# A change to a kernel

A Trainium2 kernel in Tile for eight cores. Each change is traced through the code before it is run; then its result is given, and at the end why.

## The inputs

From the reference program:

~~~python
kernel_name = 'mk_adaln_d1_jaxref_r4_bf691c'
~~~

The reference program's inputs, by name, type and shape, before any split over the cores:

~~~text
L0_attn_x: bfloat16 [8, 1024, 256]
L0_attn_ln_w: bfloat16 [256]
L0_attn_ln_b: bfloat16 [256]
L0_attn_in_proj_w: bfloat16 [256, 1312]
L0_attn_conv_w: bfloat16 [768, 4]
L0_attn_conv_b: bfloat16 [768]
L0_attn_dt_bias: bfloat16 [32]
L0_attn_A_log: bfloat16 [32]
L0_attn_D_skip: bfloat16 [32]
L0_attn_rms_w: bfloat16 [512]
L0_attn_out_proj_w: bfloat16 [512, 256]
L0_attn_mlp_w1: bfloat16 [256, 1024]
L0_attn_mlp_b1: bfloat16 [1024]
L0_attn_mlp_w2: bfloat16 [1024, 256]
L0_attn_mlp_b2: bfloat16 [256]
L0_ffn_w1_w: bfloat16 [1024, 256]
L0_ffn_w1_s: bfloat16 [1024]
L0_ffn_w2_w: bfloat16 [1024, 256]
L0_ffn_w2_s: bfloat16 [1024]
L0_ffn_h1_w: bfloat16 [1024, 1024]
L0_ffn_h1_s: bfloat16 [1024]
L0_ffn_h2_w: bfloat16 [1024, 1024]
L0_ffn_h2_s: bfloat16 [1024]
L0_ffn_w3_w: bfloat16 [256, 1024]
L0_ffn_w3_s: bfloat16 [256]
L0_c: bfloat16 [8, 256]
L0_wmod: bfloat16 [256, 1536]
~~~

## The kernel

This version passes the check below.

~~~python
import numpy as np
import ml_dtypes
from concourse import mybir
BF = mybir.dt.bfloat16
F32 = mybir.dt.float32
ACT = mybir.ActivationFunctionType
OP = mybir.AluOpType
G8 = [list(range(8))]
ALL = ("core_a", "core_b", "hbm")
BLK = (1, 2, 2, 2, 1)
NB = len(BLK)
TI = tuple(sum(BLK[:b]) for b in range(NB))
def input_shard_spec():
    return {
        "L0_attn_x": (ALL, None, None),
        "L0_c": (ALL, None),
        "L0_ffn_w1_w": (ALL, None),
        "L0_ffn_w2_w": (ALL, None),
        "L0_ffn_h1_w": (ALL, None),
        "L0_ffn_h2_w": (ALL, None),
        "L0_ffn_w3_w": (ALL, None),
    }
def _consts():
    k = np.arange(128)
    kk, ii = k[:, None], k[None, :]
    half = (kk // 64) == (ii // 64)
    ident = kk == ii
    tri64 = (kk <= ii) & half
    after = kk > ii
    ones = np.ones((128, 128), bool)
    first = np.broadcast_to(kk < 64, (128, 128))
    after1 = (kk > ii) & (kk < 64)
    ind = np.repeat(kk % 8 == np.arange(8)[None, :], 128, axis=1)
    gm = (kk % 64) <= np.arange(64)[None, :]
    c16 = np.concatenate([np.asarray(a, np.float32) for a in
                          (ident, tri64, after, ones, first, after1, ind, gm)], axis=1)
    s = (k // 8) % 4
    negb = -(s % 2).astype(np.float32)
    mv = (s < 2).astype(np.float32)
    c32 = np.stack([negb, mv, 1 - mv, mv - 1, mv], axis=1).astype(np.float32)
    return c16.astype(ml_dtypes.bfloat16), c32
def kernel(tc, ins, outs):
    nc = tc.nc
    out = outs[0]
    x_d = ins["L0_attn_x"]
    cst = tc.alloc_tile_pool(name="cst", bufs=1)
    wk = tc.alloc_tile_pool(name="wk", bufs=2)
    wk1 = tc.alloc_tile_pool(name="wk1", bufs=1)
    pd = tc.alloc_tile_pool(name="pd", bufs=2, space=_psum())
    pf = tc.alloc_tile_pool(name="pf", bufs=3, space=_psum())
    ps = tc.alloc_tile_pool(name="ps", bufs=3, space=_psum())
    def T(shape, dt, name, tag=None):
        return cst.tile(shape, dt, name=name, tag=tag or name)
    def bc(ap, axis, n):
        a = ap.unsqueeze(axis)
        shp = list(a.shape)
        shp[axis] = n
        return a.to_broadcast(shp)
    xs = T([128, 8, 256], BF, "xs")
    xv = x_d[0].rearrange("(i p) d -> p i d", p=128)
    nc.sync.dma_start(xs[:, 0:1, :], xv[:, 0:1, :])
    crow = T([128, 2], BF, "crow")
    nc.scalar.dma_start(crow[:], ins["L0_c"][:, :].rearrange("o (k p) -> p (o k)", p=128))
    wmod = T([128, 2, 1536], BF, "wmod", "x1")
    wmv = ins["L0_wmod"][:, :].rearrange("(k p) n -> p k n", p=128)
    nc.sync.dma_start(wmod[:, :, 0:512], wmv[:, :, 0:512])
    c16n, c32n = _consts()
    c16_d = nc.inline_tensor(c16n, name="c16_const")
    c32_d = nc.inline_tensor(c32n, name="c32_const")
    c16 = T([128, 1856], BF, "c16")
    c32 = T([128, 5], F32, "c32")
    nc.scalar.dma_start(c16[:, 0:768], c16_d[:, 0:768])
    ident = c16[:, 0:128]
    tri64, after, ones, first, after1 = (c16[:, 128 * j:128 * j + 128] for j in range(1, 6))
    ind = c16[:, 768:1792].rearrange("p (h i) -> p h i", h=8)
    gm = c16[:, 1792:1856]
    R_LW, R_LB, R_CB, R_RMS, R_B1, R_S1, R_S2, R_H1, R_H2, R_S3, R_B2 = 0, 2, 4, 10, 14, 22, 30, 38, 46, 54, 56
    nrow = 58
    rows = T([64, 128], BF, "rows")
    def rowload(eng, key, r0, n):
        eng.dma_start(rows[r0:r0 + n, :], ins[key][:].rearrange("(r c) -> r c", c=128))
    def rowb(key, n, name, eng):
        t = T([128, n], BF, name)
        eng.dma_start(t[:], ins[key][:].unsqueeze(0).to_broadcast([128, n]))
        return t
    w_in = T([128, 2, 1312], BF, "w_in")
    w_iv = ins["L0_attn_in_proj_w"][:, :].rearrange("(k p) n -> p k n", p=128)
    nc.sync.dma_start(w_in[:, :, 512:1312], w_iv[:, :, 512:1312])
    rowload(nc.gpsimd, "L0_attn_ln_w", R_LW, 2)
    rowload(nc.gpsimd, "L0_attn_ln_b", R_LB, 2)
    rowload(nc.gpsimd, "L0_attn_conv_b", R_CB, 6)
    dtb = rowb("L0_attn_dt_bias", 32, "dtb", nc.gpsimd)
    alog = rowb("L0_attn_A_log", 32, "alog", nc.gpsimd)
    cwr = T([6, 128, 4], BF, "cwr")
    nc.sync.dma_start(cwr[:], ins["L0_attn_conv_w"][:, :].rearrange("(r c) k -> r c k", c=128))
    nat = T([128, 2, 1024], BF, "nat", "x2")
    nat1 = wk1.tile([128, 2, 256], BF, name="nat1", tag="g2")
    nat3 = wk1.tile([32, 1024], BF, name="nat3", tag="hg")
    nc.sync.dma_start(nat1[:, 0, :], ins["L0_ffn_w1_w"][:, :])
    nc.sync.dma_start(nat1[:, 1, :], ins["L0_ffn_w2_w"][:, :])
    nc.sync.dma_start(nat[:, 0, :], ins["L0_ffn_h1_w"][:, :])
    nc.sync.dma_start(nat[:, 1, :], ins["L0_ffn_h2_w"][:, :])
    nc.sync.dma_start(nat3[:], ins["L0_ffn_w3_w"][:, :])
    nc.sync.dma_start(xs[:, 1:3, :], xv[:, 1:3, :])
    nc.sync.dma_start(c16[:, 768:1856], c16_d[:, 768:1856])
    nc.sync.dma_start(c32[:], c32_d[:, :])
    nc.sync.dma_start(w_in[:, :, 0:512], w_iv[:, :, 0:512])
    dsk = T([4, 8], BF, "dsk")
    nc.sync.dma_start(dsk[:], ins["L0_attn_D_skip"][:].rearrange("(r c) -> r c", c=8))
    rowload(nc.sync, "L0_attn_rms_w", R_RMS, 4)
    for key, r0 in (("L0_attn_mlp_b1", R_B1), ("L0_ffn_w1_s", R_S1),
                    ("L0_ffn_w2_s", R_S2), ("L0_ffn_h1_s", R_H1), ("L0_ffn_h2_s", R_H2)):
        rowload(nc.sync, key, r0, 8)
    rowload(nc.sync, "L0_ffn_w3_s", R_S3, 2)
    rowload(nc.sync, "L0_attn_mlp_b2", R_B2, 2)
    nc.sync.dma_start(wmod[:, :, 512:1536], wmv[:, :, 512:1536])
    wo = T([128, 4, 256], BF, "wo")
    nc.sync.dma_start(wo[:], ins["L0_attn_out_proj_w"][:, :].rearrange("(k p) n -> p k n", p=128))
    m1 = T([128, 2, 1024], BF, "m1")
    nc.sync.dma_start(m1[:], ins["L0_attn_mlp_w1"][:, :].rearrange("(k p) n -> p k n", p=128))
    m2 = T([128, 8, 256], BF, "m2")
    nc.sync.dma_start(m2[:], ins["L0_attn_mlp_w2"][:, :].rearrange("(k p) n -> p k n", p=128))
    nc.sync.dma_start(xs[:, 3:8, :], xv[:, 3:8, :])
    cols = T([128, 64], F32, "cols")
    kcol = T([128, 32], F32, "kcol")
    modb = T([128, 3, 256], BF, "modb")
    gw = T([128, 256], F32, "gw")
    gab2 = T([128, 256], BF, "gab2")
    mcol = T([128, 8], F32, "mcol")
    hres = T([128, 8, 256], BF, "hres")
    xn1 = T([128, 8, 256], BF, "xn1")
    XT = T([128, 2, 1024], BF, "XT")
    dtv = T([128, 8, 32], F32, "dtv")
    dah = T([128, 8, 4, 4, 8], BF, "dah")
    dal = T([128, 8, 4, 4, 8], BF, "dal")
    S = T([128, 512], BF, "S")
    dD = T([128, 4, 128], BF, "dD")
    dC = T([128, 6, 4, 128], BF, "dC")
    Ar = T([128, 32], F32, "Ar")
    cT = T([128, 2], BF, "cT")
    cB = T([128, 2, 128], BF, "cB")
    xpad = []
    for i in range(2):
        t = T([128, 16, 96], BF, f"xpad{i}")
        nc.vector.memset(t[:], 0.0)
        xpad.append(t)
    nh = T([128, 2], F32, "nh")
    nc.vector.memset(nh[:], -0.5)
    def rstd_of(mv, n, name):
        r = wk.tile([128, 2], F32, name=name + "r")
        v = wk.tile([128, 2], F32, name=name + "v")
        nc.gpsimd.tensor_scalar(v[:, 0:n], mv, 1e-5, None, op0=OP.add)
        nc.gpsimd.tensor_tensor(r[:, 0:n], v[:, 0:n], nh[:, 0:n], op=OP.pow)
        return r
    def ln_stats(src, n, name):
        st = wk.tile([128, 2, 6], F32, name=name + "st")
        mv = wk.tile([128, 2, 2], F32, name=name + "mv")
        for i in range(n):
            nc.vector.bn_stats(st[:, i, :], src[:, i, :])
            nc.vector.bn_aggr(mv[:, i, :], st[:, i, :])
        return mv, rstd_of(mv[:, 0:n, 1], n, name)
    def ln_apply(dst, src, n, stats):
        mv, r = stats
        for i in range(n):
            nc.vector.tensor_scalar(dst[:, i, :], src[:, i, :], mv[:, i, 0:1], r[:, i:i + 1],
                                    op0=OP.subtract, op1=OP.mult)
    def layernorm(dst, src, n, name):
        ln_apply(dst, src, n, ln_stats(src, n, name))
    def to_channels(dst, src, n, scale, bias, act=False):
        for k in range(2):
            tp = ps.tile([128, 2, 128], BF, name="tp", tag="sm")
            for i in range(n):
                nc.tensor.transpose(tp[:, i, :], src[:, i, 128 * k:128 * k + 128], ident)
            tv = tp[:, 0:n, :].rearrange("p a b -> p (a b)")
            if act:
                nc.scalar.activation(dst(k), tv, ACT.Identity, scale=scale(k), bias=bias(k))
            else:
                nc.vector.tensor_scalar(dst(k), tv, scale(k), bias(k), op0=OP.mult, op1=OP.add)
    def tap(m, k):
        return kcol[:, 8 + 6 * k + m:9 + 6 * k + m]
    def lnw(k):
        return cols[:, R_LW + k:R_LW + k + 1]
    def lnb(k):
        return cols[:, R_LB + k:R_LB + k + 1]
    def mod_rows(j):
        mp = pf.tile([128, 2, 256], F32, name="mp", tag="ff")
        for kt in range(2):
            nc.tensor.matmul(mp[:].rearrange("p a b -> p (a b)"), lhsT=cB[:, kt, :],
                             rhs=wmod[:, kt, 512 * j:512 * j + 512], start=kt == 0, stop=kt == 1)
        return mp
    def prep0():
        nc.scalar.activation(cT[:], crow[:], ACT.Silu)
        nc.vector.tensor_copy(cB[:], bc(cT[:], 2, 128))
        return mod_rows(0)
    def prep1():
        rps = ps.tile([128, 64], BF, name="rps", tag="sm")
        nc.tensor.transpose(rps[:, 0:10], rows[0:10, :], ident[0:10, 0:10])
        nc.vector.tensor_copy(cols[:, 0:10], rps[:, 0:10])
        kps = ps.tile([128, 64], BF, name="kps", tag="sm")
        for k in range(4):
            nc.tensor.transpose(kps[:, 8 + 6 * k:14 + 6 * k], cwr[:, :, k], ident[0:6, 0:6])
        nc.vector.tensor_copy(kcol[:, 8:32], kps[:, 8:32])
    def taps(ms, put):
        for m in ms:
            for k in range(4):
                put(dC[:, m, k, :], ident, tap(m, k))
    def on_act(o, i, sc):
        nc.scalar.activation(o, i, ACT.Copy, scale=sc)
    def on_dve(o, i, sc):
        nc.vector.tensor_scalar(o, i, sc, None, op0=OP.mult)
    def on_pool(o, i, sc):
        nc.gpsimd.tensor_scalar(o, i, sc, None, op0=OP.mult)
    def prep2():
        rps = ps.tile([128, 64], BF, name="rps", tag="sm")
        nc.tensor.transpose(rps[:, 0:nrow], rows[0:nrow, :], ident[0:nrow, 0:nrow])
        nc.scalar.copy(cols[:, 10:nrow], rps[:, 10:nrow])
        dsk16 = T([4, 8, 16], BF, "dsk16")
        nc.gpsimd.tensor_copy(dsk16[:], bc(dsk[:], 2, 16))
        kps = ps.tile([128, 64], BF, name="kps", tag="sm")
        nc.tensor.transpose(kps[:, 0:4], dsk16[:].rearrange("p a b -> p (a b)"), ident[0:4, 0:4])
        nc.scalar.copy(kcol[:, 0:4], kps[:, 0:4])
        for t in range(4):
            on_act(dD[:, t, :], ident, kcol[:, t:t + 1])
    def prep3():
        mc = ps.tile([128, 4, 2], F32, name="mc", tag="sm")
        for j in range(8):
            for kt in range(2):
                nc.tensor.matmul(mc[:, j // 2, j % 2:j % 2 + 1], lhsT=wmod[:, kt, 512 + 128 * j:640 + 128 * j],
                                 rhs=cT[:, kt:kt + 1], start=kt == 0, stop=kt == 1)
        ms4 = T([128, 4, 2], F32, "ms4")
        nc.scalar.copy(ms4[:], mc[:])
        ve = nc.gpsimd
        ve.tensor_copy(mcol[:, 0:4:2], ms4[:, 1, :])
        ve.tensor_scalar(mcol[:, 4:8:2], ms4[:, 2, :], 1.0, None, op0=OP.add)
        ga, gb = ms4[:, 0:4:3, :], T([128, 2, 2], F32, "gates")
        mg = T([128, 2, 2], F32, "mg")
        ve.tensor_scalar(mg[:], ga, 0.25, -0.25, op0=OP.max, op1=OP.add)
        sg = T([128, 2, 2], F32, "sg")
        ve.tensor_scalar(sg[:], ga, -0.25, None, op0=OP.min)
        ve.tensor_tensor(mg[:], mg[:], sg[:], op=OP.add)
        ve.tensor_scalar(sg[:], ga, 0.0, 0.5, op0=OP.is_ge, op1=OP.mult)
        ve.tensor_tensor(gb[:], mg[:], sg[:], op=OP.add)
        gv = T([128, 4, 2], F32, "gv")
        gh = T([128, 2], BF, "gh")
        ve.tensor_copy(gv[:, 0, :], gb[:, 0, :])
        ve.tensor_tensor(gv[:, 1, :], gb[:, 0, :], cols[:, R_B2:R_B2 + 2], op=OP.mult)
        ve.tensor_tensor(gv[:, 2, :], gb[:, 1, :], cols[:, R_S3:R_S3 + 2], op=OP.mult)
        ve.tensor_copy(gh[:], gv[:, 2, :])
        ve.tensor_tensor(gv[:, 3, :], gv[:, 2, :], gh[:], op=OP.subtract)
        yield
        dg = wk1.tile([128, 4, 2, 128], BF, name="dg", tag="a")
        for v in range(4):
            for k in range(2):
                on_act(dg[:, v, k, :], ident, gv[:, v, k:k + 1])
        br = pf.tile([128, 2, 256], F32, name="br", tag="ff")
        bw = pf.tile([128, 256], F32, name="bw", tag="ff")
        for v in range(2):
            nc.tensor.matmul(br[:, v, :], lhsT=ones, rhs=dg[:, v, :, :].rearrange("p a b -> p (a b)"), start=True, stop=True)
        for v in range(2, 4):
            nc.tensor.matmul(bw[:], lhsT=ones, rhs=dg[:, v, :, :].rearrange("p a b -> p (a b)"), start=v == 2, stop=v == 3)
        nc.scalar.copy(modb[:, 2, :], br[:, 0, :])
        nc.scalar.copy(gab2[:], br[:, 1, :])
        nc.scalar.copy(gw[:], bw[:])
        yield
    mineA = wk1.tile([128, 2, 2, 128], BF, name="mineA", tag="a")
    mineB = T([128, 2, 8, 128], BF, "mineB", "x3")
    mineC = T([128, 8, 32], BF, "mineC")
    gA = T([128, 8, 512], BF, "gA")
    gB1 = T([128, 8, 1024], BF, "gB1")
    gB2 = T([128, 8, 1024], BF, "gB2")
    gC = T([128, 8, 256], BF, "gC")
    def gather(*pairs):
        with tc.collective(replica_groups=G8, shared_outs=[d[:] for d, _ in pairs], sems=len(pairs)) as cc:
            for (dst, src), recv in zip(pairs, cc.sems):
                cc.remote_dma_broadcast_einops(dst[:], src, remote_sem=recv, repeat="R p f -> S p R f")
            for (dst, src), recv in zip(pairs, cc.sems):
                cc.wait_inc(recv, 16, acquire=[dst[:]])
    def weights():
        ta = pf.tile([128, 4, 128], BF, name="ta", tag="ff")
        for w in range(2):
            for k in range(2):
                nc.tensor.transpose(ta[:, 2 * w + k, :], nat1[:, w, 128 * k:128 * k + 128], ident)
        nc.scalar.copy(mineA[:].rearrange("p a b c -> p (a b) c"), ta[:])
        yield
        for w in range(2):
            tb = pf.tile([128, 8, 128], BF, name="tb", tag="ff")
            for k in range(8):
                nc.tensor.transpose(tb[:, k, :], nat[:, w, 128 * k:128 * k + 128], ident)
            nc.scalar.copy(mineB[:, w, :, :], tb[:])
            yield
        tcp = pf.tile([128, 8, 32], BF, name="tcp", tag="ff")
        for k in range(8):
            nc.tensor.transpose(tcp[:, k, :], nat3[:, 128 * k:128 * k + 128], ident[0:32, 0:32])
        nc.scalar.copy(mineC[:], tcp[:])
        gather((gA, mineA[:].rearrange("p a b c -> p (a b c)")),
               (gB1, mineB[:, 0, :, :].rearrange("p b c -> p (b c)")),
               (gB2, mineB[:, 1, :, :].rearrange("p b c -> p (b c)")),
               (gC, mineC[:].rearrange("p b c -> p (b c)")))
    def A1(mt, kt):
        return gA[:, mt, 128 * kt:128 * kt + 128]
    def A2(mt, kt):
        return gA[:, mt, 256 + 128 * kt:256 + 128 * kt + 128]
    w3r = gC[:].rearrange("p r (k o) -> p k r o", k=8)
    EX = [dict() for _ in range(NB)]
    def norms(b):
        n, i0 = BLK[b], TI[b]
        hn = wk.tile([128, 2, 256], BF, name="hn")
        st = ln_stats(xs[:, i0:i0 + n, :], n, "la")
        yield
        ln_apply(hn, xs[:, i0:i0 + n, :], n, st)
        mp = EX[b].pop("mp", None)
        if mp is not None:
            nc.vector.scalar_tensor_tensor(hn[:, 0, :], mp[:, 1, :], 1.0, hn[:, 0, :], op0=OP.add, op1=OP.mult)
            nc.vector.tensor_tensor(hres[:, 0, :], hn[:, 0, :], mp[:, 0, :], op=OP.add)
        else:
            ve = nc.gpsimd if b in (1, 3) else nc.vector
            ve.tensor_tensor(hn[:, 0:n], hn[:, 0:n], bc(modb[:, 1, :], 1, n), op=OP.mult)
            ve.tensor_tensor(hres[:, i0:i0 + n, :], hn[:, 0:n], bc(modb[:, 0, :], 1, n), op=OP.add)
        hm = wk.tile([128, 2, 256], BF, name="hm")
        st = ln_stats(hres[:, i0:i0 + n, :], n, "lb")
        yield
        ln_apply(hm, hres[:, i0:i0 + n, :], n, st)
        if b == 1:
            yield
        to_channels(lambda k: XT[:, k, 128 * i0:128 * (i0 + n)], hm, n, lnw, lnb, act=b in (2, 3))
        if b == 1:
            yield
        dps = ps.tile([128, 2, 32], F32, name="dps", tag="sm")
        for i in range(n):
            for k in range(2):
                nc.tensor.matmul(dps[:, i, :], lhsT=XT[:, k, 128 * (i0 + i):128 * (i0 + i) + 128],
                                 rhs=w_in[:, k, 1280:1312], start=k == 0, stop=k == 1)
        nc.vector.tensor_tensor(dtv[:, i0:i0 + n, :], dps[:, 0:n], bc(dtb[:], 1, n), op=OP.add)
        yield
    def softplus(i0, i1):
        n = i1 - i0
        nc.scalar.activation(dtv[:, i0:i1, :], dtv[:, i0:i1, :], ACT.Softplus)
        ve = nc.gpsimd
        da = wk1.tile([128, 2, 32], F32, name="da")
        ve.tensor_tensor(da[:, 0:n], dtv[:, i0:i1, :], bc(Ar[:], 1, n), op=OP.mult)
        ve.tensor_scalar(da[:, 0:n], da[:, 0:n], -87.0, None, op0=OP.max)
        for i in range(n):
            dav = bc(da[:, i, :].rearrange("p (r q) -> p r q", q=8), 2, 4)
            ve.tensor_copy(dah[:, i0 + i], dav)
            ve.tensor_tensor(dal[:, i0 + i], dav, dah[:, i0 + i], op=OP.subtract)
    def pre(b):
        n, i0 = BLK[b], TI[b]
        cs = ps.tile([128, 2, 128], F32, name="cs", tag="sm")
        for i in range(n):
            nc.tensor.matmul(cs[:, i, :], lhsT=dah[:, i0 + i].rearrange("p r s q -> p (r s q)"), rhs=tri64,
                             start=True, stop=False)
            nc.tensor.matmul(cs[:, i, :], lhsT=dal[:, i0 + i].rearrange("p r s q -> p (r s q)"), rhs=tri64,
                             start=False, stop=True)
        chi = wk1.tile([128, 2, 128], BF, name="chi")
        nc.vector.tensor_copy(chi[:, 0:n], cs[:, 0:n])
        W = wk1.tile([128, 2, 128], BF, name="W")
        nc.vector.scalar_tensor_tensor(W[:, 0:n], chi[:, 0:n], c32[:, 0:1], cs[:, 0:n], op0=OP.mult, op1=OP.add)
        LT = wk.tile([128, 2, 128], BF, name="LT")
        nc.vector.tensor_scalar(LT[:, 0:n], W[:, 0:n], c32[:, 3:4], c32[:, 4:5], op0=OP.mult, op1=OP.add)
        V = wk1.tile([128, 2, 128], BF, name="V")
        nc.vector.tensor_scalar(V[:, 0:n], W[:, 0:n], c32[:, 1:2], c32[:, 2:3], op0=OP.mult, op1=OP.add)
        Rr = []
        for i in range(n):
            R = wk.tile([128, 8, 128], BF, name="Rr")
            nc.vector.tensor_tensor(R[:], bc(V[:, i, :], 1, 8), ind, op=OP.mult)
            Rr.append(R)
        EX[b].update(LT=LT, Rr=Rr)
    def exps(b):
        n, i0 = BLK[b], TI[b]
        e = EX[b]
        LT = e["LT"]
        cu = ps.tile([128, 2, 5, 32], F32, name="cu", tag="sm")
        for j, lw in enumerate((tri64, after, ones, first, after1)):
            for src, st in ((dah, True), (dal, False)):
                nc.tensor.matmul(cu[:, 0:n, j, :].rearrange("p n (r q) -> p n r q", q=8), lhsT=lw,
                                 rhs=src[:, i0:i0 + n, :, 0, :], start=st, stop=not st)
        ed = wk.tile([128, 2, 5, 32], F32, name="ed")
        nc.scalar.activation(ed[:, 0:n].rearrange("p n a b -> p (n a b)"),
                             cu[:, 0:n].rearrange("p n a b -> p (n a b)"), ACT.Exp)
        e["ed"] = ed
        e["MT"] = [[] for _ in range(n)]
        yield
        for i in range(n):
            for r in range(0, 4, 2):
                MT = wk.tile([128, 16, 64], BF, name="MT", bufs=4)
                df = [pd.tile([128, 512], F32, name=f"df{rr}", tag="diff") for rr in range(2)]
                for rr in range(2):
                    q0 = 32 * (r + rr)
                    for jh in range(2):
                        nc.tensor.matmul(
                            df[rr][64 * jh:64 * jh + 64, :], lhsT=LT[q0:q0 + 32, i, 64 * jh:64 * jh + 64],
                            rhs=e["Rr"][i][q0:q0 + 32, :, 64 * jh:64 * jh + 64],
                            start=True, stop=True, tile_position=(q0, 64 * jh))
                for rr in range(2):
                    nc.scalar.activation(MT[:, 8 * rr:8 * rr + 8, :].rearrange("p h i -> p (h i)"), df[rr][:], ACT.Exp)
                e["MT"][i].append(MT)
                yield
    def clamp(b, only=None):
        for i in range(BLK[b]) if only is None else (only,):
            for MT in EX[b]["MT"][i]:
                nc.vector.tensor_scalar(MT[:], MT[:], 1.0, None, op0=OP.min)
    def inproj(b):
        n, i0 = BLK[b], TI[b]
        tb = 128 * n
        xpre = wk.tile([128, 6, 4 + 256], BF, name="xpre")
        if b == 0:
            nc.vector.memset(xpre[:, :, 0:4], 0.0)
        else:
            pt = 128 * BLK[b - 1]
            nc.gpsimd.tensor_copy(xpre[:, :, 0:4], EX[b - 1]["xpre"][:, :, pt:pt + 4])
        EX[b]["xpre"] = xpre
        for m in (4, 0, 2):
            mmp = pf.tile([128, 2, 256], F32, name="mmp", tag="ff")
            for j in range(2):
                for k in range(2):
                    nc.tensor.matmul(mmp[:, j, 0:tb], lhsT=w_in[:, k, 512 + 128 * (m + j):640 + 128 * (m + j)],
                                     rhs=XT[:, k, 128 * i0:128 * i0 + tb], start=k == 0, stop=k == 1)
            nc.scalar.copy(xpre[:, m:m + 2, 4:4 + tb], mmp[:, :, 0:tb])
            yield
    def conv(b):
        n, i0 = BLK[b], TI[b]
        tb = 128 * n
        e = EX[b]
        xpre = e["xpre"]
        xc = wk.tile([128, 6, 256], BF, name="xc")
        zs = wk.tile([128, 4, 256], BF, name="zs")
        e["xc"], e["zs"] = xc, zs
        for m in (4, 0, 2):
            cp = pf.tile([128, 2, 256], F32, name="mmp", tag="ff")
            for j in range(2):
                for k in range(4):
                    nc.tensor.matmul(cp[:, j, 0:tb], lhsT=dC[:, m + j, k, :], rhs=xpre[:, m + j, 1 + k:1 + k + tb],
                                     start=k == 0, stop=k == 3)
            for j in range(2):
                nc.scalar.activation(xc[:, m + j, 0:tb], cp[:, j, 0:tb], ACT.Silu,
                                     bias=cols[:, R_CB + m + j:R_CB + m + j + 1])
            yield
        for m in range(0, 4, 2):
            mmp = pf.tile([128, 2, 256], F32, name="mmp", tag="ff")
            for j in range(2):
                for k in range(2):
                    nc.tensor.matmul(mmp[:, j, 0:tb], lhsT=w_in[:, k, 128 * (m + j):128 + 128 * (m + j)],
                                     rhs=XT[:, k, 128 * i0:128 * i0 + tb], start=k == 0, stop=k == 1)
            nc.scalar.activation(zs[:, m:m + 2, 0:tb], mmp[:, :, 0:tb], ACT.Silu)
            yield
    def scan_a(b, i):
        e = EX[b]
        xc = e["xc"]
        if True:
            c = TI[b] + i
            t0 = 128 * i
            hs = [slice(t0, t0 + 64), slice(t0 + 64, t0 + 128)]
            xp = ps.tile([128, 5, 128], BF, name="xp", tag="sm")
            for t in range(4):
                nc.tensor.transpose(xp[:, t, :], xc[:, t, t0:t0 + 128], ident)
            nc.tensor.transpose(xp[:, 4, :], xc[:, 4, t0:t0 + 128], ident)
            xq = xpad[c % 2]
            xqw = xq[:].rearrange("p h (a e) -> p h a e", a=2)[:, :, :, 0:16]
            nc.vector.tensor_tensor(xqw, xp[:, 0:4, :].rearrange("p t (h a e) -> p (t h) a e", a=2, e=16),
                                    bc(dtv[:, c, :].rearrange("p (h a) -> p h a", a=2), 3, 16), op=OP.mult)
            Bt = wk.tile([128, 128], BF, name="Bt")
            nc.vector.tensor_copy(Bt[:], xp[:, 4, :])
            gp = ps.tile([128, 128], F32, name="gp", tag="sm")
            for jh in range(2):
                nc.tensor.matmul(gp[64 * jh:64 * jh + 64, 0:64], lhsT=xc[:, 4, hs[jh]], rhs=xc[:, 5, hs[jh]],
                                 start=True, stop=True, tile_position=(0, 64 * jh), skip_group_check=True)
            nc.tensor.matmul(gp[0:64, 64:128], lhsT=xc[:, 4, hs[0]], rhs=xc[:, 5, hs[1]],
                             start=True, stop=True, tile_position=(0, 0), skip_group_check=True)
            GT = wk.tile([128, 64], BF, name="GT")
            nc.vector.tensor_tensor(GT[:], gp[:, 0:64], gm, op=OP.mult)
            GO = wk.tile([64, 64], BF, name="GO")
            nc.vector.tensor_copy(GO[:], gp[0:64, 64:128])
            e["ch", i] = dict(xq=xq, xqw=xqw, Bt=Bt, GT=GT, GO=GO)
    def scan_p(b, i):
        e = EX[b]
        ed = e["ed"]
        h = e["ch", i]
        xqw = h["xqw"]
        if True:
            c = TI[b] + i
            def edh(j, p=128):
                return bc(ed[0:p, i, j, :].rearrange("p (h a) -> p h a", a=2), 3, 16)
            S1 = Sd = xd = None
            if c < 7:
                xd = wk.tile([128, 16, 2, 16], BF, name="xd")
                nc.gpsimd.tensor_tensor(xd[:], xqw, edh(1), op=OP.mult)
            xv = wk.tile([64, 16, 2, 16], BF, name="xv")
            nc.gpsimd.tensor_tensor(xv[:], xqw[0:64], edh(4, 64), op=OP.mult)
            if c > 0:
                S1 = wk.tile([128, 512], BF, name="S1")
                nc.gpsimd.tensor_tensor(S1[:].rearrange("p (h e) -> p h e", e=16),
                                        S[:].rearrange("p (h e) -> p h e", e=16), bc(ed[:, i, 3, :], 2, 16), op=OP.mult)
            if 0 < c < 7:
                Sd = wk.tile([128, 32, 16], F32, name="Sd", bufs=1)
                nc.gpsimd.tensor_tensor(Sd[:], S[:].rearrange("p (h e) -> p h e", e=16),
                                        bc(ed[:, i, 2, :], 2, 16), op=OP.mult)
            h.update(S1=S1, Sd=Sd, xd=xd, xv=xv)
    def scan_m(b, i):
        GT = EX[b]["ch", i]["GT"]
        for MT in EX[b]["MT"][i]:
            nc.vector.tensor_tensor(MT[:], MT[:], bc(GT[:], 1, 16), op=OP.mult)
    def scan_b(b, i):
        e = EX[b]
        xc, ed = e["xc"], e["ed"]
        h = e["ch", i]
        S1, Sd, xd, xv, Bt, GO = h["S1"], h["Sd"], h["xd"], h["xv"], h["Bt"], h["GO"]
        if True:
            c = TI[b] + i
            t0 = 128 * i
            hs = [slice(t0, t0 + 64), slice(t0 + 64, t0 + 128)]
            yop = ps.tile([128, 512], F32, name="yop", tag="sm")
            lo_p = 0 if c > 0 else 64
            if c > 0:
                nc.tensor.matmul(yop[0:64, :], lhsT=xc[:, 5, hs[0]], rhs=S[:], start=True, stop=True,
                                 tile_position=(0, 0))
                nc.tensor.matmul(yop[64:128, :], lhsT=xc[:, 5, hs[1]], rhs=S1[:], start=True, stop=False,
                                 tile_position=(0, 64))
            nc.tensor.matmul(yop[64:128, :], lhsT=GO[:], rhs=xv[:].rearrange("p h a e -> p (h a e)"),
                             start=c == 0, stop=True, tile_position=(0, 64))
            yo = wk.tile([128, 32, 16], BF, name="yo")
            if c == 0:
                nc.gpsimd.memset(yo[0:64], 0.0)
            nc.vector.tensor_tensor(yo[lo_p:128], yop[lo_p:128].rearrange("p (h e) -> p h e", e=16),
                                    bc(ed[lo_p:128, i, 0, :], 2, 16), op=OP.mult)
            if c < 7:
                sp = ps.tile([128, 512], F32, name="sp", tag="sm")
                nc.tensor.matmul(sp[:], lhsT=Bt[:], rhs=xd[:].rearrange("p h a e -> p (h a e)"), start=True, stop=True)
                if c == 0:
                    nc.vector.tensor_copy(S[:], sp[:])
                else:
                    nc.vector.tensor_tensor(S[:], Sd[:].rearrange("p h e -> p (h e)"), sp[:], op=OP.add)
            h["yo"] = yo
    def gated_a(b, i):
        e = EX[b]
        xc, zs = e["xc"], e["zs"]
        if True:
            t0 = 128 * i
            h = e["ch", i]
            xq, MTs, yo = h["xq"], e["MT"][i], h["yo"]
            yps = [ps.tile([128, 4, 64], F32, name=f"yp{jh}", tag="sm") for jh in range(2)]
            for t in range(4):
                for par in range(2):
                    for s in range(4):
                        pr = 4 * t + s
                        hd = 2 * pr + par
                        for jh in range(2):
                            q0 = 64 * jh
                            nc.tensor.matmul(yps[jh][32 * s:32 * s + 32, t, :],
                                             lhsT=xq[q0:q0 + 64, pr, 32 * par:32 * par + 32],
                                             rhs=MTs[hd // 16][q0:q0 + 64, hd % 16, :],
                                             start=(t == 0 and par == 0), stop=False,
                                             skip_group_check=True, tile_position=(q0, 32 * s))
            yg = wk.tile([128, 4, 128], BF, name="yg")
            for jh in range(2):
                sl = slice(t0 + 64 * jh, t0 + 64 * jh + 64)
                for t in range(4):
                    nc.tensor.matmul(yps[jh][:, t, :], lhsT=dD[:, t, :], rhs=xc[:, t, sl], start=False,
                                     stop=False, skip_group_check=True)
                for t in range(4):
                    nc.tensor.matmul(yps[jh][:, t, :], lhsT=yo[:, 8 * t:8 * t + 8, :].rearrange("p h e -> p (h e)"),
                                     rhs=ident[:, 64 * jh:64 * jh + 64], start=False, stop=t == 3,
                                     skip_group_check=True)
                nc.vector.tensor_tensor(yg[:, :, 64 * jh:64 * jh + 64], yps[jh][:], zs[:, :, sl], op=OP.mult)
            y2 = wk.tile([128, 4, 128], BF, name="y2")
            nc.gpsimd.tensor_tensor(y2[:], yg[:], yg[:], op=OP.mult)
            h["yg"], h["y2"] = yg, y2
    def gated_b(b, i):
        e = EX[b]
        h = e["ch", i]
        yg, y2 = h["yg"], h["y2"]
        if i == 0:
            e["o2"] = wk.tile([128, 2, 256], BF, name="o2")
        o2 = e["o2"]
        if True:
            c = TI[b] + i
            op_ = ps.tile([128, 257], F32, name="op_", tag="sm")
            for t in range(4):
                nc.tensor.matmul(op_[:, 0:256], lhsT=yg[:, t, :], rhs=wo[:, t, :], start=t == 0, stop=t == 3)
            for t in range(4):
                nc.tensor.matmul(op_[:, 256:257], lhsT=y2[:, t, :], rhs=ones[:, 0:1], start=t == 0, stop=t == 3)
            ms = wk.tile([128, 1], F32, name="ms")
            nc.vector.tensor_scalar(ms[:], op_[:, 256:257], 1.0 / 512, None, op0=OP.mult)
            rs = rstd_of(ms[:], 1, "rs")
            nc.vector.scalar_tensor_tensor(o2[:, i, :], op_[:, 0:256], rs[:, 0:1], hres[:, c, :],
                                           op0=OP.mult, op1=OP.add)
    def norm2(b):
        n, i0 = BLK[b], TI[b]
        e = EX[b]
        h2 = wk.tile([128, 2, 256], BF, name="h2", tag="hn")
        layernorm(h2, e["o2"], n, "lc")
        e["h2"] = h2
    def tr2(b):
        n = BLK[b]
        i0 = TI[b]
        h2T = wk.tile([128, 2, 256], BF, name="h2T")
        to_channels(lambda k: h2T[:, k, 0:128 * n], EX[b]["h2"], n, lnw, lnb, act=b == 0)
        EX[b]["h2T"] = h2T
    def mlp1(b):
        tb = 128 * BLK[b]
        e = EX[b]
        h2T = e["h2T"]
        a = wk1.tile([128, 8, 256], BF, name="a")
        e["a"] = a
        for m in range(0, 8, 2):
            mmp = pf.tile([128, 2, 256], F32, name="mmp", tag="ff")
            for j in range(2):
                for k in range(2):
                    nc.tensor.matmul(mmp[:, j, 0:tb], lhsT=m1[:, k, 128 * (m + j):128 + 128 * (m + j)],
                                     rhs=h2T[:, k, 0:tb], start=k == 0, stop=k == 1)
            for j in range(2):
                nc.scalar.activation(a[:, m + j, 0:tb], mmp[:, j, 0:tb], ACT.Relu,
                                     bias=cols[:, R_B1 + m + j:R_B1 + m + j + 1])
            yield
    def mlp2(b):
        n, i0 = BLK[b], TI[b]
        e = EX[b]
        o2, a = e["o2"], e["a"]
        xb = wk.tile([128, 2, 256], BF, name="xb")
        nc.gpsimd.tensor_tensor(xb[:, 0:n], xs[:, i0:i0 + n, :], bc(gab2[:], 1, n), op=OP.add)
        for i in range(n):
            c = i0 + i
            mo = pf.tile([128, 256], F32, name="mo", tag="ff")
            for k in range(8):
                nc.tensor.matmul(mo[:], lhsT=a[:, k, 128 * i:128 * i + 128], rhs=m2[:, k, :],
                                 start=k == 0, stop=k == 7)
            at = wk.tile([128, 256], BF, name="at")
            nc.vector.tensor_tensor(at[:], mo[:], o2[:, i, :], op=OP.add)
            nc.vector.tensor_tensor(at[:], at[:], modb[:, 2, :], op=OP.mult)
            nc.vector.tensor_tensor(xn1[:, c, :], at[:], xb[:, i, :], op=OP.add)
            yield
        h3 = wk.tile([128, 2, 256], BF, name="h3", tag="hm")
        st = ln_stats(xn1[:, i0:i0 + n, :], n, "ld")
        yield
        ln_apply(h3, xn1[:, i0:i0 + n, :], n, st)
        e["h3"] = h3
    def tr3(b):
        n = BLK[b]
        h3T = wk.tile([128, 2, 256], BF, name="h3T")
        to_channels(lambda k: h3T[:, k, 0:128 * n], EX[b]["h3"], n, lambda k: mcol[:, 4 + 2 * k:5 + 2 * k],
                    lambda k: mcol[:, 2 * k:2 * k + 1])
        EX[b]["h3T"] = h3T
    def ffn1(b):
        tb = 128 * BLK[b]
        h3T = EX[b]["h3T"]
        hg = wk1.tile([128, 8, 256], BF, name="hg")
        EX[b]["hg"] = hg
        for m in range(8):
            uv = pf.tile([128, 2, 256], F32, name="mmp", tag="ff")
            for k in range(2):
                nc.tensor.matmul(uv[:, 0, 0:tb], lhsT=A1(m, k), rhs=h3T[:, k, 0:tb], start=k == 0, stop=k == 1)
            for k in range(2):
                nc.tensor.matmul(uv[:, 1, 0:tb], lhsT=A2(m, k), rhs=h3T[:, k, 0:tb], start=k == 0, stop=k == 1)
            su = wk.tile([128, 256], BF, name="su")
            nc.scalar.activation(su[:, 0:tb], uv[:, 0, 0:tb], ACT.Silu, scale=cols[:, R_S1 + m:R_S1 + m + 1])
            nc.vector.scalar_tensor_tensor(hg[:, m, 0:tb], uv[:, 1, 0:tb], cols[:, R_S2 + m:R_S2 + m + 1],
                                           su[:, 0:tb], op0=OP.mult, op1=OP.mult)
            if m % 2:
                yield
    hold, held = [], []
    def release():
        hold.pop()
        for g in held:
            g()
        held.clear()
    def ffnh(b, src, w, R_, name):
        tb = 128 * BLK[b]
        src = EX[b][src]
        dst = (T([128, 8, 256], BF, name, "x1") if name == "g1" else
               wk1.tile([128, 8, 256], BF, name=name))
        EX[b][name] = dst
        for m in range(0, 8, 2):
            hp = pf.tile([128, 2, 256], F32, name="mmp", tag="ff")
            for j in range(2):
                for k in range(8):
                    nc.tensor.matmul(hp[:, j, 0:tb], lhsT=w[:, m + j, 128 * k:128 * k + 128], rhs=src[:, k, 0:tb],
                                     start=k == 0, stop=k == 7)
            def gelus(m=m, hp=hp):
                for j in range(2):
                    nc.scalar.activation(dst[:, m + j, 0:tb], hp[:, j, 0:tb], ACT.Gelu,
                                         scale=cols[:, R_ + m + j:R_ + m + j + 1])
            if hold:
                held.append(gelus)
            else:
                gelus()
            yield
    def ffn3(b):
        n, i0 = BLK[b], TI[b]
        g2 = EX[b]["g2"]
        ov = out[:, :, :].rearrange("r (i p) d -> p r i d", p=128)
        ogs = []
        for i in range(n):
            c = i0 + i
            wp = pf.tile([128, 256], F32, name="mo", tag="ff")
            for k in range(8):
                nc.tensor.matmul(wp[:], lhsT=g2[:, k, 128 * i:128 * i + 128], rhs=w3r[:, k], start=k == 0, stop=k == 7)
            ot = wk.tile([128, 256], F32, name="ot")
            nc.vector.tensor_tensor(ot[:], wp[:], gw[:], op=OP.mult)
            of = wk.tile([128, 256], BF, name="of")
            nc.vector.tensor_tensor(of[:], ot[:], xn1[:, c, :], op=OP.add)
            ogs.append((T([128, 8, 256], BF, f"og{c}", "x2" if c % 2 == 0 else "x3"), of[:]))
            if i < n - 1:
                yield
        gather(*ogs)
        for i, (og, _) in enumerate(ogs):
            nc.sync.dma_start(ov[:, :, i0 + i, :], og[:])
        yield
    def run(g):
        for _ in g:
            pass
    def chain(*gs):
        for g in gs:
            yield from g
    def take(g, k):
        for _ in range(k):
            if next(g, g) is g:
                return
    def mixer(b, nn, fh=iter(()), ex=None):
        n = BLK[b]
        scan_a(b, 0)
        scan_p(b, 0)
        yield
        if n > 1:
            scan_a(b, 1)
            yield
        if b > 0:
            scan_m(b, 0)
        scan_b(b, 0)
        if n > 1:
            scan_p(b, 1)
        yield
        gated_a(b, 0)
        take(nn, 1)
        yield
        if n > 1:
            scan_m(b, 1)
            scan_b(b, 1)
        gated_b(b, 0)
        yield
        if n > 1:
            gated_a(b, 1)
            take(nn, 1)
            yield
        if ex is not None:
            hold.append(1)
            take(ex, 2)
            take(fh, 1)
        if n > 1:
            gated_b(b, 1)
        norm2(b)
        if ex is not None:
            take(ex, 1)
            take(fh, 1)
            run(ex)
            release()
            take(fh, 1)
        else:
            yield
            yield
        tr2(b)
        yield
        run(mlp1(b))
        run(nn)
        yield
        run(mlp2(b))
    def interleave(*gs):
        gs = list(gs)
        while gs:
            for g in list(gs):
                if next(g, g) is g:
                    gs.remove(g)
                else:
                    yield
    def prologue():
        n0, n1, n2, w, p3 = norms(0), norms(1), norms(2), weights(), prep3()
        m = mixer(0, iter(()))
        take(n0, 1)
        EX[0]["mp"] = mp = prep0()
        take(n0, 1)
        prep1()
        taps((4, 5), on_dve)
        nc.scalar.activation(Ar[:], alog[:], ACT.Exp)
        taps((0, 1), on_act)
        run(n0)
        nc.vector.tensor_scalar(Ar[:], Ar[:], -1.0, None, op0=OP.mult)
        taps((2, 3), on_pool)
        softplus(0, 1)
        run(inproj(0))
        pre(0)
        nc.vector.tensor_scalar(modb[:, 1, :], mp[:, 1, :], 1.0, None, op0=OP.add)
        nc.vector.tensor_copy(modb[:, 0, :], mp[:, 0, :])
        run(conv(0))
        take(n1, 1)
        e0 = exps(0)
        take(e0, 1)
        take(n1, 1)
        take(m, 1)
        run(e0)
        take(n1, 1)
        clamp(0)
        take(n1, 1)
        prep2()
        scan_m(0, 0)
        take(n1, 1)
        for t in range(4):
            on_pool(wo[:, t, :], wo[:, t, :], cols[:, R_RMS + t:R_RMS + t + 1])
        take(m, 1)
        softplus(1, 1 + BLK[1])
        take(p3, 1)
        take(m, 1)
        pre(1)
        run(w)
        take(p3, 1)
        take(m, 1)
        e1, ip = exps(1), inproj(1)
        take(e1, 1)
        take(ip, 1)
        take(e1, 1)
        take(m, 1)
        take(ip, 1)
        take(e1, 1)
        take(ip, 1)
        take(e1, 1)
        take(n2, 1)
        take(m, 2)
        run(e1)
        take(n2, 1)
        cv = conv(1)
        f1 = ffn1(0)
        fh = chain(ffnh(0, "hg", gB1, R_H1, "g1"), ffnh(0, "g1", gB2, R_H2, "g2"))
        n3, ex, mp = norms(3), exps(2), mlp2(1)
        take(cv, 2)
        take(m, 1)
        take(cv, 1)
        scan_a(1, 0)
        scan_p(1, 0)
        take(m, 2)
        clamp(1, 0)
        run(m)
        scan_m(1, 0)
        take(cv, 1)
        scan_a(1, 1)
        run(cv)
        scan_b(1, 0)
        scan_p(1, 1)
        tr3(0)
        clamp(1, 1)
        scan_m(1, 1)
        take(f1, 1)
        gated_a(1, 0)
        take(f1, 1)
        scan_b(1, 1)
        run(n2)
        take(f1, 1)
        gated_b(1, 0)
        gated_a(1, 1)
        run(f1)
        softplus(TI[2], TI[3])
        take(fh, 1)
        gated_b(1, 1)
        take(fh, 1)
        norm2(1)
        take(n3, 1)
        take(fh, 3)
        tr2(1)
        take(fh, 1)
        run(mlp1(1))
        take(n3, 1)
        run(fh)
        pre(2)
        run(mp)
        ip, f3 = inproj(2), ffn3(0)
        take(ex, 2)
        take(ip, 1)
        take(ex, 1)
        take(ip, 1)
        take(ex, 1)
        tr3(1)
        run(n3)
        take(f3, 1)
        run(ex)
        softplus(TI[3], TI[4])
        run(ip)
        run(f3)
    Eng = mybir.EngineType
    with tc.manual_schedule(engines={Eng.Activation, Eng.PE, Eng.DVE, Eng.Pool}):
        prologue()
        for b in range(1, NB):
            f3 = ffn3(b - 1) if b > 1 else iter(())
            last = b + 1 == NB
            f1 = ffn1(b)
            fh = chain(ffnh(b, "hg", gB1, R_H1, "g1"), ffnh(b, "g1", gB2, R_H2, "g2"))
            if 1 < b and b + 2 < NB:
                softplus(TI[b + 2], TI[b + 2] + BLK[b + 2])
            if not last and b > 1:
                for _ in inproj(b + 1):
                    take(f3, 1)
            run(f3)
            cv = conv(b + 1) if not last else iter(())
            take(cv, 2)
            if b > 1:
                tr3(b)
            if last:
                run(f1)
                run(fh)
                break
            ex = exps(b + 2) if b + 2 < NB else None
            m = mixer(b + 1, norms(b + 3) if b + 3 < NB else iter(()), fh, ex)
            take(f1, 1)
            take(cv, 1)
            if ex is not None:
                pre(b + 2)
            take(f1, 1)
            take(m, 1)
            take(cv, 1)
            take(f1, 1)
            if BLK[b + 1] > 1:
                take(m, 1)
            run(cv)
            clamp(b + 1)
            run(f1)
            for _ in m:
                take(fh, 1)
            run(fh)
        run(ffn3(NB - 1))
    for p in (ps, pf, pd, wk1, wk, cst):
        p.release()
def _psum():
    import concourse.bass as bass
    return bass.MemoryType.PSUM
~~~

## The check

Each version is built for the chip and then run in the instruction-level simulator with its race detector on. The run must end, and the outputs must be finite and agree with the reference within bounds. A version can fail by a data race, a semaphore race, a deadlock, NaN or inf, wrong values, a read of memory that it has not written, or a refusal by the build. The simulator fills memory that was never written with NaN and refuses most reads of bytes that still belong to an earlier tile. Tile gives a tile its slot at its first write; tiles of one tag take their slots in the order in which the code first writes them, while other ready work may be reordered; a deadlock over slots is found when the kernel is built.

## Change 1, to the kernel above

~~~diff
--- before.py
+++ after.py
@@ -248,7 +248,7 @@
         ve.tensor_copy(gh[:], gv[:, 2, :])
         ve.tensor_tensor(gv[:, 3, :], gv[:, 2, :], gh[:], op=OP.subtract)
         yield
-        dg = wk1.tile([128, 4, 2, 128], BF, name="dg", tag="a")
+        dg = T([128, 4, 2, 128], BF, "dg")
         for v in range(4):
             for k in range(2):
                 on_act(dg[:, v, k, :], ident, gv[:, v, k:k + 1])
@@ -611,12 +611,15 @@
                 nc.scalar.activation(a[:, m + j, 0:tb], mmp[:, j, 0:tb], ACT.Relu,
                                      bias=cols[:, R_B1 + m + j:R_B1 + m + j + 1])
             yield
+    def base(b):
+        n, i0 = BLK[b], TI[b]
+        EX[b]["xb"] = xb = wk.tile([128, 2, 256], BF, name="xb")
+        nc.gpsimd.tensor_tensor(xb[:, 0:n], xs[:, i0:i0 + n, :], bc(gab2[:], 1, n), op=OP.add)
     def mlp2(b):
         n, i0 = BLK[b], TI[b]
         e = EX[b]
         o2, a = e["o2"], e["a"]
-        xb = wk.tile([128, 2, 256], BF, name="xb")
-        nc.gpsimd.tensor_tensor(xb[:, 0:n], xs[:, i0:i0 + n, :], bc(gab2[:], 1, n), op=OP.add)
+        xb = e["xb"]
         for i in range(n):
             c = i0 + i
             mo = pf.tile([128, 256], F32, name="mo", tag="ff")
@@ -761,6 +764,8 @@
         run(mlp1(b))
         run(nn)
         yield
+        if b > 0:
+            base(b)
         run(mlp2(b))
     def interleave(*gs):
         gs = list(gs)
@@ -801,15 +806,16 @@
         prep2()
         scan_m(0, 0)
         take(n1, 1)
+        take(m, 1)
+        softplus(1, 1 + BLK[1])
+        take(m, 1)
         for t in range(4):
             on_pool(wo[:, t, :], wo[:, t, :], cols[:, R_RMS + t:R_RMS + t + 1])
-        take(m, 1)
-        softplus(1, 1 + BLK[1])
+        pre(1)
+        take(p3, 1)
         take(p3, 1)
         take(m, 1)
-        pre(1)
-        run(w)
-        take(p3, 1)
+        base(0)
         take(m, 1)
         e1, ip = exps(1), inproj(1)
         take(e1, 1)
@@ -823,6 +829,7 @@
         take(n2, 1)
         take(m, 2)
         run(e1)
+        run(w)
         take(n2, 1)
         cv = conv(1)
         f1 = ffn1(0)
@@ -866,6 +873,7 @@
         run(mlp1(1))
         take(n3, 1)
         run(fh)
+        base(1)
         pre(2)
         run(mp)
         ip, f3 = inproj(2), ffn3(0)
~~~

### Trace

1. Hunks in order.
 - `dg` leaves `wk1` tag "a" for its own 2048-byte slot in `cst`.
 - A new `base(b)` allocates `xb` (`wk`, 2 slots), writes it on Pool from `xs` and `gab2`, and stores it in `EX[b]`.
 - `mlp2` reads `e["xb"]`.
 - `mixer` calls `base(b)` before `mlp2` when `b > 0`.
 - In the prologue, `wo` scaling, `softplus`, `pre(1)`, the two `p3` takes and the takes of `m` are reordered, and `base(0)` is added.
 - `run(w)` moves below `run(e1)`.
 - `base(1)` is added before `pre(2)`.

2. `dg` space. Tag "a" stays 4096 bytes because `a` is [128, 8, 256] BF. `cst` grows by 2048 bytes per partition. The large tiles come to about 121 KB in `cst`, 66 KB in `wk` and 14 KB in `wk1`, about 197 KiB in all. The Trainium skill gives about 208 KiB usable, so space holds.

3. `xb` for each block. Does every `mlp2` find its key? Block 0 has `base(0)`, block 1 has `base(1)` before `run(mp)`, and blocks 2 to 4 go through `mixer(b + 1, ...)` with `b > 0`. `gab2` is written by `nc.scalar.copy(gab2[:], br[:, 1, :])` in the second `p3` step, which precedes `base(0)`. The operands are SBUF tensors on Pool, which is legal. All keys and bytes are written before use.

4. `wo` scaling. Its reader is `gated_b`, and its factor comes from `cols`, written in `prep2`. For block 0 (n = 1) the yields of `mixer` are: 1 `scan_a`/`scan_p`; 2 `scan_b`; 3 `gated_a`; 4 `gated_b`; 5 `norm2`; 6 nothing; 7 `tr2`; 8 `mlp1`; then `mlp2` to the end. The new order takes step 1, then 2, `softplus`, 3, `wo` scaling, then 4. The scaled weights precede `gated_b`, so this hunk holds.

5. Does the number of takes stay the same? Before the change, three takes lay between `prep2` and `e1, ip = exps(1), inproj(1)`: steps 2, 3, 4. After it there are four: two added lines plus the two context lines, so steps 2, 3, 4, 5. The e1 section then has `take(m, 1)` (formerly step 5, now 6) and `take(m, 2)` (formerly 6 and 7, now 7 and 8). Step 8 is `run(mlp1(b))`, so `mlp1(0)` is now issued before `run(e1)`.

6. What does that do to tag "a", which has one slot? Before: `mineA` was written in `run(w)`, then `dg`, then `a(0)`. Now `a(0)` gets its first write in step 8, and `nc.scalar.copy(mineA[:]...)` comes afterwards in the moved `run(w)`. The slot follows first writes, so `mineA` must wait for the release of `a(0)`.

7. When is `a(0)` released? Its last reader is `nc.tensor.matmul(mo[:], lhsT=a[:, k, ...])` in `mlp2(0)`, step 9. That is issued at `take(m, 1)` after `take(cv, 2)`, well below `run(w)`.

8. Could PE reach that matmul while ACT sits at the `mineA` copy? The block runs under `tc.manual_schedule` with Activation and PE listed, so their written order is taken as fixed. In `weights()`, PE fills `ta`, `tb`, `tb`, `tcp`, all tag "ff" with `bufs=3`. The evacuating copies are all on ACT, behind or equal to the `mineA` copy. `ta`, `tb`, `tb` take the three slots, and `tcp` needs the one freed by that very copy. PE stops at `tcp`; ACT stops at `mineA`; the matmul of `mlp2(0)` is behind PE's stop. The cycle is closed: ACT waits for `a(0)`, whose reader is behind `tcp`, which waits for ACT.

9. Could the slot go the other way, to `mineA` first? Then ACT's Relu into `a(0)` would wait for `mineA`, whose write is later on ACT, and that also never ends.

10. Remaining places. `nat1` (tag "g2") and `nat3` (tag "hg") are read in `run(w)`, still ahead of `ffn1(0)` and `ffnh(0)`, so those tags keep their order. `pre(1)` follows `softplus(1, 3)`, which writes `dah` and `dal`. `base(1)` is only early by a few Pool instructions. None of these adds a fault.

11. Weighing: the single-slot cycle on tag "a" holds on every schedule that keeps the written engine order, and a slot deadlock is found at the build, before any value exists. The forecast is a deadlock.

Verdict before the run: it deadlocks (chance of passing: 4 in 100).

### Result

The version deadlocked.

~~~text
concourse.bass_interp.DeadlockException: Deadlock detected!
Tile tcp_815 (needed by I-816, InstMatmult from kernel.py::293) is waiting for a slot of tag 'ff' of pool 'pf' (bufs=3); all of that tag's slots are held by ta_789, tb_795, tb_805.
Tile mineA_187 (needed by I-794, InstTensorCopy from kernel.py::283) is waiting for a slot of tag 'a' of pool 'wk1' (bufs=1); all of that tag's slots are held by a_751.
If the tiles on a line above must be live at the same time, raise bufs= for their tag or give some of them another tag.
Core 0, ins I-804, InstTensorCopy from kernel.py::289 deadlocked waiting for instruction I-794, InstTensorCopy from kernel.py::283 to start in instruction I-804
Core 0, ins I-814, InstTensorCopy from kernel.py::289 deadlocked waiting for instruction I-804, InstTensorCopy from kernel.py::289 to start in instruction I-814
Core 0, ins I-817, InstMatmult from kernel.py::293 deadlocked waiting for instruction I-816, InstMatmult from kernel.py::293 to start in instruction I-817
Core 0, ins I-818, InstMatmult from kernel.py::293 deadlocked waiting for instruction I-817, InstMatmult from kernel.py::293 to start in instruction I-818
Core 0, ins I-820, InstMatmult from kernel.py::293 deadlocked waiting for instruction I-818, InstMatmult from concourse/kernel
~~~

## Trying a fix

Steps 6 to 8 of the trace found this fault: mineA_187 wants the one slot of tag 'a' that a_751 holds, and tcp_815 wants a slot of 'ff' held by ta_789, tb_795 and tb_805. The repair tried here keeps mineA out of the slot of a(0).

~~~diff
--- before.py
+++ after.py
@@ -263,5 +263,5 @@
         nc.scalar.copy(gw[:], bw[:])
         yield
-    mineA = wk1.tile([128, 2, 2, 128], BF, name="mineA", tag="a")
+    mineA = T([128, 2, 2, 128], BF, "mineA")
     mineB = T([128, 2, 8, 128], BF, "mineB", "x3")
     mineC = T([128, 8, 32], BF, "mineC")
~~~

With its own slot in cst, the mineA copy waits only for its transposes, so ta drains, tcp gets its slot, and PE reaches mlp2(0). Tag 'a' is left to the MLP tiles. The cost is 1024 bytes per partition on about 197 KiB, under the usable 208 KiB. nat1 and nat3 are still read before hg and g2 are written. The remaining risk is a hidden fault in the later gather or the moved takes, and it looks small. Chance of passing: 90 in 100.

The patched version passed the check.

The pass confirms that a separate slot for `mineA` removes the deadlock, and that the forecast's doubt about the gather and the moved takes came to nothing in the simulator; the patched version was not run on a chip. The patch cures the fault. It gives up 1024 bytes per partition and no part of the change, and adds no wait. No other place needs the same mend.

## Why change 1 failed

The deciding rule is that a tag's slots go by first write, in the order of the code. It comes from the check's text; that `manual_schedule` keeps the written order on its listed engines is read from the call, and the wait of I-804 on I-794 agrees with it. In the passing kernel `run(w)` preceded the Relu writes of `mlp1(0)`, so `mineA` had the slot of tag "a" first and nothing closed a cycle.

On a chip. The build stops while the instructions are being ordered, so no program exists and nothing reaches a chip.

The trace in hindsight. The cause was the right one, and steps 5 to 8 decided it. One side remark is false: step 10 has `base(1)` "early by a few Pool instructions", but only `pre(2)` stands between it and `run(mp)`, and `pre` issues PE and DVE work alone, so none. What the trace says of the `xb` keys, the `wo` scaling and the space is borne out in the simulator, since the patched version keeps those lines, adds 1024 bytes and passes. Step 9's reverse order was not run.

To carry over. When a change moves a generator's run or adds, drops or moves a take in a manually ordered schedule, list the first writes of every tag that it touches in the new order. Then check, for each tile that must wait for a slot, that no read or write of the earlier tile whose slot it needs is issued, on the fixed engine queues, behind the later tile's write or behind work that waits for it, as the transposes into `tcp` do here.
